# A change to a kernel

A Trainium2 kernel in Tile for eight cores. Each change is traced through the code before it is run; then its result is given, and at the end why.

## The inputs

From the reference program:

~~~python
kernel_name = 'mk_adj_preln_d1_adj_r2_1e0d8c'
_drawn_inputs = setup_float32
def setup_float32(seed: int=0):
    np.random.seed(seed)
    _w = jnp.asarray
    def _rec_inputs():
        import jax
        import jax.numpy as jnp
        _gk = jax.random.key(0)
        x = -0.0005207 + 1.001 * jax.random.normal(jax.random.fold_in(_gk, 1), (3327, 256), jnp.float32)
        _a = jax.random.bernoulli(jax.random.fold_in(_gk, 2), 0.00961827, (3327, 3327))
        _a = jnp.logical_or(_a, jnp.eye(3327, dtype=bool))
        _af = _a.astype(jnp.float32)
        _af = _af * jax.random.uniform(jax.random.fold_in(_gk, 3), (3327, 3327), jnp.float32, 0.05, 1)
        adj = _af
        return (x, adj)
    x, adj = _rec_inputs()
    def _L0_gnn_setup():
        import jax, jax.numpy as jnp
        import numpy as np
        N, D_IN, D_ATTN, STEPS, P_NUC, TAU = (2048, 256, 64, 2, 0.9, 1.0)
        LN_EPS = 1e-05
        def _xavier(key, shape):
            fan_in, fan_out = (shape[-2], shape[-1])
            lim = np.sqrt(6.0 / (fan_in + fan_out))
            return jax.random.uniform(key, shape, jnp.float32, -lim, lim)
        def _adj_from_feats(Xa, W1, W2, W3):
            Q = Xa @ W1
            K = Xa @ W3
            logits = Q @ W2 @ K.T / TAU
            idx = jnp.argsort(-logits, axis=1)
            vals = jnp.take_along_axis(logits, idx, axis=1)
            csum = jnp.cumsum(jax.nn.softmax(vals, axis=1), axis=1)
            k_i = jnp.sum(csum < P_NUC, axis=1) + 1
            ranks = jnp.arange(logits.shape[1])[None, :]
            keep_sorted = ranks < k_i[:, None]
            inv = jnp.argsort(idx, axis=1)
            keep = jnp.take_along_axis(keep_sorted, inv, axis=1)
            masked = jnp.where(keep, logits, -jnp.inf)
            return jax.nn.softmax(masked, axis=1)
        key = jax.random.key(0)
        ks = jax.random.split(key, 9)
        return {'X': jax.random.normal(ks[0], (N, D_IN), jnp.float32), 'S': jax.random.uniform(ks[1], (N, N), jnp.float32), 'W1': _xavier(ks[2], (D_IN, D_ATTN)), 'W2': _xavier(ks[3], (D_ATTN, D_ATTN)), 'W3': _xavier(ks[4], (D_IN, D_ATTN)), 'U1': _xavier(ks[5], (STEPS, D_IN, D_IN)), 'U2': _xavier(ks[6], (STEPS, D_IN, D_IN)), 'U3': _xavier(ks[7], (STEPS, D_IN, D_IN)), 'gamma': jnp.ones((D_IN,), jnp.float32), 'beta': jnp.zeros((D_IN,), jnp.float32)}
    _L0_gnn_all = _L0_gnn_setup()
    _L0_gnn_in = {k: v for k, v in _L0_gnn_all.items() if k in ('W1', 'W2', 'W3', 'U1', 'U2', 'U3', 'gamma', 'beta')}
    del _L0_gnn_all
    return {'x': x, 'adj': adj, 'L0_gnn_W1': _L0_gnn_in['W1'], 'L0_gnn_W2': _L0_gnn_in['W2'], 'L0_gnn_W3': _L0_gnn_in['W3'], 'L0_gnn_U1': _L0_gnn_in['U1'], 'L0_gnn_U2': _L0_gnn_in['U2'], 'L0_gnn_U3': _L0_gnn_in['U3'], 'L0_gnn_gamma': _L0_gnn_in['gamma'], 'L0_gnn_beta': _L0_gnn_in['beta']}
def setup_float32(seed=0):
    import zlib
    import numpy as np
    out = dict(_drawn_inputs(seed))
    spreads = {'L0_gnn_gamma': (1.0, 0.2), 'L0_gnn_beta': (0.0, 0.1)}
    factors = {}
    for name, (base, spread) in spreads.items():
        noise = np.random.default_rng([zlib.crc32(name.encode()), seed]).standard_normal(out[name].shape)
        drawn = base * np.exp(spread * noise) if base else spread * noise
        out[name] = jnp.asarray(drawn.astype(out[name].dtype))
    for name, factor in factors.items():
        out[name] = (out[name] * factor).astype(out[name].dtype)
    return out
def setup_inputs():
    return {k: jnp.asarray(v).astype(jnp.bfloat16) for k, v in setup_float32(0).items()}
~~~

## The kernel

This version passes the check below.

~~~python
import numpy as np
import concourse.bass as bass
from concourse import mybir
from concourse.masks import make_identity
A = mybir.AluOpType
F = mybir.ActivationFunctionType
AX = mybir.AxisListType
BF = mybir.dt.bfloat16
F16 = mybir.dt.float16
F32 = mybir.dt.float32
U32 = mybir.dt.uint32
N = 3327
NP = 3328
OWN = 416
QW = 832
D = 256
DA = 64
EPS = 1e-5
PN = 0.9
ROUNDS = 8
FA = 512
NB = 26
PIECES = ((2, 0, 13), (2, 13, 13), (3, 0, 26))
CH1, CH2 = 5120, 4096
WSCALE = 16384.0
LOGSCALE = 14 * float(np.log(2.0))
GROUPS = [list(range(8))]
QT = [(0, 128), (128, 128), (256, 128), (384, 32)]
def input_shard_spec():
    return {}
def kernel(tc, ins, outs):
    nc = tc.nc
    out = outs[0]
    x, adj = ins["x"], ins["adj"]
    W1, W2, W3 = ins["L0_gnn_W1"], ins["L0_gnn_W2"], ins["L0_gnn_W3"]
    U1, U2, U3 = ins["L0_gnn_U1"], ins["L0_gnn_U2"], ins["L0_gnn_U3"]
    gam, bet = ins["L0_gnn_gamma"], ins["L0_gnn_beta"]
    V, S, G, PE = nc.vector, nc.scalar, nc.gpsimd, nc.tensor
    flag_np = np.ones((8, 32), np.float32)
    flag_np[7, 31] = 0.0
    flags = nc.inline_tensor(flag_np, name="rowflags")
    gm_np = (np.arange(128)[:, None] % 32 == np.arange(128)[None, :] % 32).astype(np.float32)
    gmat = nc.inline_tensor(gm_np, name="gmat")
    pid = nc.sync.partition_id()
    row0 = pid * OWN
    last = nc.s_assert_le(pid * OWN + (OWN - 1) - (pid // 7), N - 1)
    with tc.sbuf_pool(name="c", bufs=1) as cp, \
         tc.sbuf_pool(name="big", bufs=1) as bp, \
         tc.sbuf_pool(name="wt", bufs=2) as wp, \
         tc.sbuf_pool(name="w", bufs=3) as sp, \
         tc.psum_pool(name="psl", bufs=2) as pl, \
         tc.psum_pool(name="pss", bufs=2) as ps, \
         tc.psum_pool(name="psa", bufs=2) as pa:
        one1 = cp.tile([1, 1], F32, name="one1")
        V.memset(one1[:], 1.0)
        warm = cp.tile([1, 1], F32, name="warm")
        S.activation(warm[:], one1[:], F.Exp)
        xo = cp.tile([128, 4, D], BF, name="xo")
        nc.sync.dma_start(out=xo[:, 0:3, :], in_=x[bass.ds(row0, 384), :].rearrange("(t p) f -> p t f", p=128))
        nc.sync.dma_start(out=xo[0:31, 3, :], in_=x[bass.ds(row0 + 384, 31), :])
        nc.sync.dma_start(out=xo[31:32, 3, :], in_=x[bass.ds(last, 1), :])
        w1 = cp.tile([128, 2, DA], BF, name="w1")
        w3 = cp.tile([128, 2, 2, DA], BF, name="w3")
        w2 = cp.tile([DA, 2, DA], BF, name="w2")
        for i in range(2):
            nc.scalar.dma_start(out=w3[:, :, i, :], in_=W3[:, :].rearrange("(k p) f -> p k f", p=128))
        nc.scalar.dma_start(out=w1[:], in_=W1[:, :].rearrange("(k p) f -> p k f", p=128))
        for i in range(2):
            nc.scalar.dma_start(out=w2[:, i, :], in_=W2[:, :])
        So = bp.tile([128, 4, NP], BF, name="So", tag="big1")
        V.memset(So[:, :, N:NP], 0.0)
        for t in range(3):
            nc.sync.dma_start(out=So[:, t, 0:N], in_=adj[bass.ds(row0 + 128 * t, 128), :])
        nc.sync.dma_start(out=So[0:31, 3, 0:N], in_=adj[bass.ds(row0 + 384, 31), :])
        nc.sync.dma_start(out=So[31:32, 3, 0:N], in_=adj[bass.ds(last, 1), :])
        flag = cp.tile([32, 1], F32, name="flag")
        nc.sync.dma_start(out=flag[:], in_=flags[bass.ds(pid, 1), :].rearrange("a p -> p a"))
        gm = cp.tile([128, 128], F32, name="gm")
        nc.sync.dma_start(out=gm[:], in_=gmat[:, :])
        u12 = cp.tile([128, 2, 2, 2, D], BF, name="u12")
        for i, U in enumerate((U1, U2)):
            for s in range(2):
                nc.sync.dma_start(out=u12[:, s, :, i, :], in_=U[s, :, :].rearrange("(k p) f -> p k f", p=128))
        u3 = cp.tile([128, 2, 2, D], BF, name="u3")
        nc.sync.dma_start(out=u3[:], in_=U3[:, :, :].rearrange("s (k p) f -> p s k f", p=128))
        gb = cp.tile([128, 2, D], BF, name="gb")
        nc.sync.dma_start(out=gb[:, 0, :], in_=gam[:].partition_broadcast(128))
        nc.sync.dma_start(out=gb[:, 1, :], in_=bet[:].partition_broadcast(128))
        idb = cp.tile([128, 128], BF, name="idb")
        idf = cp.tile([128, 128], F32, name="idf")
        make_identity(nc, idf[:])
        V.tensor_copy(idb[:], idf[:])
        idh = cp.tile([128, 128], F16, name="idh")
        G.tensor_copy(idh[:], idf[:])
        gmh = cp.tile([128, 128], F16, name="gmh")
        G.tensor_copy(gmh[:], gm[:])
        onesb = cp.tile([128, 1], BF, name="onesb")
        V.memset(onesb[:], 1.0)
        mhalf = cp.tile([128, 4], F32, name="mhalf")
        V.memset(mhalf[:], -0.5)
        snd = cp.tile([128, 4, D], BF, name="snd")
        def ln_stats(src, n):
            st = sp.tile([128, 6], F32, name="lnst")
            mv = sp.tile([128, 2], F32, name="lnmv")
            rs = sp.tile([128, 2], F32, name="lnrs")
            V.bn_stats(st[:n], src)
            V.bn_aggr(mv[:n], st[:n])
            V.tensor_scalar(rs[:n, 0:1], mv[:n, 1:2], EPS, None, A.add)
            G.tensor_tensor(rs[:n, 0:1], rs[:n, 0:1], mhalf[:n, 0:1], A.pow)
            return mv, rs
        mv4 = cp.tile([128, 4, 2], F32, name="mv4")
        V.memset(mv4[:], 1.0)
        rs4 = cp.tile([128, 2, 4], F32, name="rs4")
        for t, (o, n) in enumerate(QT):
            st = sp.tile([128, 6], F32, name="lnst")
            V.bn_stats(st[:n], xo[:n, t, :])
            V.bn_aggr(mv4[:n, t, :], st[:n])
        V.tensor_scalar(rs4[:, 0, :], mv4[:, :, 1], EPS, None, A.add)
        G.tensor_tensor(rs4[:, 0, :], rs4[:, 0, :], mhalf[:], A.pow)
        V.scalar_tensor_tensor(rs4[:, 1, :], mv4[:, :, 0], -1.0, rs4[:, 0, :], A.mult, A.mult)
        for t, (o, n) in enumerate(QT):
            if t % 2 == 0:
                S.activation(snd[:n, t, :], xo[:n, t, :], F.Relu, bias=rs4[:n, 1, t:t + 1], scale=rs4[:n, 0, t:t + 1])
            else:
                V.tensor_scalar(snd[:n, t, :], xo[:n, t, :], rs4[:n, 0, t:t + 1], rs4[:n, 1, t:t + 1], A.mult, A.add)
                V.tensor_scalar(snd[:n, t, :], snd[:n, t, :], 0.0, None, A.max)
        def transpose_feat(src, dst, pool=ps, tag="s"):
            for k in range(2):
                p = pool.tile([128, OWN], BF, name="ptr", tag=tag)
                for t, (o, n) in enumerate(QT):
                    PE.transpose(p[:, o:o + n], src(t, n)[:, 128 * k:128 * (k + 1)], idb[:n, :n])
                V.tensor_copy(dst[:, k, :], p[:])
        hT = cp.tile([128, 2, OWN], BF, name="hT")
        transpose_feat(lambda t, n: snd[:n, t, :], hT)
        def proj_k(src, sfx):
            pk = ps.tile([128, OWN], F32, name="pk", tag="s")
            for k in range(2):
                PE.matmul(pk[:], w3[:, k, :, :].rearrange("p a f -> p (a f)"), src[:, k, :], start=(k == 0), stop=(k == 1))
            kT = cp.tile([128, OWN], BF, name="kT" + sfx)
            V.tensor_copy(kT[:], pk[:])
            return kT
        def proj_q(src, sfx):
            pq = ps.tile([DA, OWN], F32, name="pq", tag="s")
            for k in range(2):
                PE.matmul(pq[:], w1[:, k, :], src[:, k, :], start=(k == 0), stop=(k == 1))
            qT = sp.tile([DA, OWN], BF, name="qT")
            S.activation(qT[:], pq[:], F.Copy)
            pq2 = ps.tile([128, OWN], F32, name="pq2", tag="s")
            PE.matmul(pq2[:], w2[:].rearrange("p a f -> p (a f)"), qT[:], start=True, stop=True)
            q2T = cp.tile([128, OWN], BF, name="q2T" + sfx)
            S.activation(q2T[:], pq2[:], F.Copy)
            return q2T
        def gather_rows(src, w, sfx, shared, sems, cc):
            main, tail = shared
            inc = cc.remote_dma_broadcast_einops(main[:], src[:, 0:3, :], remote_sem=sems[0], repeat="R p t f -> S p R t f")
            cc.remote_dma_broadcast_einops(tail[:], src[0:32, 3, :], remote_sem=sems[1], repeat="R p f -> S p R f")
        def merge_tail(tail, dst):
            for g in range(4):
                eng = nc.sync
                eng.dma_start(out=dst[32 * g:32 * g + 32, :, :], in_=tail[:].rearrange("p (h g) f -> p g h f", g=4)[:, g, :, :])
        def blocks(main, tail):
            for b in range(NB):
                yield b, (main[:, b // 3, b % 3, :] if b < 24 else tail[:, b - 24, :])
        kT = proj_k(hT, "0")
        KT0 = cp.tile([128, 8, OWN], BF, name="KT0", tag="KT")
        HG = bp.tile([128, 8, 3, D], BF, name="HG", tag="HG")
        HGs = bp.tile([32, 8, D], BF, name="HGs", tag="HGs")
        HGt = bp.tile([128, 2, D], BF, name="HGt", tag="HGt")
        with tc.collective(replica_groups=GROUPS, shared_outs=[KT0[:], HG[:], HGs[:]], sems=3) as cc:
            s = cc.sems
            cc.remote_dma_broadcast_einops(KT0[:], kT[:], remote_sem=s[0], repeat="R p f -> S p R f")
            gather_rows(snd, D, "h", (HG, HGs), s[1:], cc)
            cc.wait_inc(s[0], 16, acquire=[KT0[:]])
            cc.wait_inc(s[1], 16, acquire=[HG[:]])
            cc.wait_inc(s[2], 16, acquire=[HGs[:]])
        merge_tail(HGs, HGt)
        q2T0 = proj_q(hT, "0")
        E = bp.tile([128, 3, NP], F16, name="E")
        ED = bp.tile([128, QW], F16, name="ED")
        V.memset(E[:, :, N:NP], 0.0)
        V.memset(ED[96:128, QW - 1:QW], 0.0)
        pend = []
        WAIT = "wait"
        class Side:
            def __init__(self, gen):
                self.gen, self.stop = gen, False
            def run(self, budget):
                while budget > 0 and not self.stop:
                    c = next(self.gen, None)
                    if c is None:
                        return
                    if c == WAIT:
                        self.stop = len(pend) > 0 or self.fresh
                    else:
                        budget -= c
            def flush(self, limit):
                self.fresh = len(pend) > 0
                for _ in range(min(limit, len(pend))):
                    pend.pop(0)()
            def next_round(self):
                self.fresh = False
                self.stop = len(pend) > 0 and self.stop
            def finish(self):
                self.next_round()
                while True:
                    self.flush(99)
                    self.fresh = self.stop = False
                    c = next(self.gen, None)
                    if c is None:
                        break
                self.flush(99)
        def attention(q2T, KTg, sfx, side):
            KTf = KTg[:].rearrange("p r f -> p (r f)")
            def t_(shape, name, dt=F32):
                return cp.tile(shape, dt, name=name + sfx, tag=name)
            nmx, T, cst = t_([128, 4], "nmx"), t_([128, 4], "T"), t_([128, 4], "cst")
            lh, tlo = t_([128, 2, 2, 4], "lh"), t_([128, 4], "tlo")
            curs = [t_([128, 3, 4], "cur0"), t_([128, 3, 4], "cur1")]
            ths = [t_([128, 2, 2, 4], "th0"), t_([128, 2, 2, 4], "th1")]
            f2 = t_([128, 4], "f2")
            yc, m1, m2 = t_([128, 4], "yc"), t_([128, 4], "m1"), t_([128, 4], "m2")
            dC, dG, rc = t_([128, 2, 4], "dC"), t_([128, 2, 4], "dG"), t_([128, 2, 2, 4], "rc")
            ok, nok, ge, okl = (t_([128, 4], nm, U32) for nm in ("ok", "nok", "ge", "okl"))
            pd = t_([128, 2], "pd")
            ja = wp.tile([128, NP], F16, name="ja" + sfx, tag="ja", bufs=1)
            jp = wp.tile([128, 2, QW], F16, name="jp" + sfx, tag="jp", bufs=1)
            jm = wp.tile([128, NP], F16, name="jm" + sfx, tag="W")
            jv = wp.tile([128, NP], F16, name="jv" + sfx, tag="jv", bufs=1)
            t0 = [t_([128, 2], "t0%d" % t) for t in range(4)]
            V.memset(f2[:], 0.0)
            V.memset(yc[:], 0.0)
            def logit(p, o, n, a, b, h, g=0):
                PE.matmul(p, q2T[64 * h:64 * h + 64, o:o + n], KTf[64 * h:64 * h + 64, a:b],
                          start=True, stop=True, tile_position=(64 * h, 32 * g))
            def logits_d():
                p = pl.tile([128, 1024], F32, name="plog", tag="L")
                for g in range(4):
                    for h, (a, b) in enumerate(((0, 512), (512, QW))):
                        logit(p[32 * g:32 * g + 32, a:b], 384, 32, g * QW + a, g * QW + b, h, g)
                return p
            PM = [(c, min(c + 512, N)) for c in range(0, N, 512)]
            PX = [(0, FA), (FA, 1024), (1024, 2048), (2048, 3072), (3072, N)]
            def row_max(t):
                m7 = sp.tile([128, 8], F32, name="m7")
                for i, (a, b) in enumerate(PM):
                    pool, tag = ((ps, "s"), (pa, "a"))[i // 2 % 2]
                    pm = pool.tile([128, 512], F32, name="pmx", tag=tag)
                    logit(pm[:, 0:b - a], QT[t][0], 128, a, b, i % 2)
                    V.tensor_reduce(m7[:, i:i + 1], pm[:, 0:b - a], AX.X, A.max)
                V.tensor_reduce(nmx[:, t:t + 1], m7[:, 0:len(PM)], AX.X, A.max)
                V.tensor_scalar(nmx[:, t:t + 1], nmx[:, t:t + 1], -1.0, LOGSCALE, A.mult, A.add)
            def row_exp(t):
                t4 = sp.tile([128, 5], F32, name="t4")
                for i, (a, b) in enumerate(PX):
                    p = pl.tile([128, 1024], F32, name="plog", tag="L")
                    for h, c in enumerate(range(a, b, 512)):
                        e = min(c + 512, b)
                        logit(p[:, c - a:e - a], QT[t][0], 128, c, e, h)
                    S.activation(E[:, t, a:b], p[:, 0:b - a], F.Exp, bias=nmx[:, t:t + 1], accum_out=t4[:, i:i + 1])
                V.tensor_reduce(T[:, t:t + 1], t4[:], AX.X, A.add)
                if t == 2:
                    V.tensor_reduce(yc[:, 2:3], t4[:, 1:5], AX.X, A.add)
            def first_pivot(t):
                V.tensor_scalar(t0[t][:, 0:1], T[:, t:t + 1], 1.0 / N, None, A.mult)
                V.tensor_scalar(t0[t][:, 1:2], T[:, t:t + 1], -1.0 / N, None, A.mult)
            row_max(0)
            p = logits_d()
            md = sp.tile([128, 1], F32, name="md")
            V.tensor_reduce(md[:], p[:, 0:QW], AX.X, A.max)
            row_max(1)
            pt = ps.tile([1, 128], F32, name="pmt", tag="s")
            PE.matmul(pt[:], md[:], idf[:], start=True, stop=True)
            mr = sp.tile([1, 4, 32], F32, name="mr")
            V.tensor_reduce(mr[:, 0, :], pt[:].rearrange("o (g r) -> o r g", g=4), AX.X, A.max)
            V.tensor_copy(mr[:, 1:4, :], mr[:, 0:1, :].to_broadcast([1, 3, 32]))
            row_exp(0)
            row_max(2)
            pt2 = ps.tile([128, 1], F32, name="pmt2", tag="s")
            PE.matmul(pt2[:], mr[:].rearrange("o g r -> o (g r)"), one1[:], start=True, stop=True)
            V.tensor_scalar(nmx[:, 3:4], pt2[:], -1.0, LOGSCALE, A.mult, A.add)
            first_pivot(0)
            row_exp(1)
            first_pivot(1)
            p = logits_d()
            td = sp.tile([128, 2], F32, name="td")
            V.memset(td[:], 0.0)
            S.activation(ED[:, 0:QW - 1], p[:, 0:QW - 1], F.Exp, bias=nmx[:, 3:4], accum_out=td[:, 0:1])
            S.activation(ED[0:96, QW - 1:QW], p[0:96, QW - 1:QW], F.Exp, bias=nmx[0:96, 3:4], accum_out=td[0:96, 1:2])
            pt = ps.tile([128, 2], F32, name="ptd", tag="s")
            PE.matmul(pt[:], gm[:], td[:], start=True, stop=True)
            V.tensor_reduce(T[:, 3:4], pt[:], AX.X, A.add)
            first_pivot(3)
            row_exp(2)
            first_pivot(2)
            def first_bracket():
                V.tensor_scalar(ths[0][:, 0, 0, :], T[:], 1.0 / N, None, A.mult)
                V.tensor_scalar(ths[0][:, 1, 0, :], T[:], -1.0 / N, None, A.mult)
                V.tensor_scalar(cst[:], T[:], PN, None, A.mult)
                V.tensor_tensor(yc[:], yc[:], cst[:], A.subtract)
                V.tensor_scalar(lh[:, 0, 0, :], T[:], 1.0 - PN, None, A.mult)
                V.memset(lh[:, 0, 1, :], float(N))
                V.memset(tlo[:], 0.0)
                V.tensor_scalar(lh[:, 1, 0, :], T[:], -PN, None, A.mult)
                V.memset(lh[:, 1, 1, :], 0.0)
            def narrow(cur, tp):
                V.copy_predicated(lh[:, 0, :, :], okl[:].unsqueeze(1).to_broadcast([128, 2, 4]), cur[:, 0:2, :])
                V.copy_predicated(tlo[:], okl[:], tp)
            def one_round(r):
                cur, th, nth = curs[r % 2], ths[r % 2], ths[(r + 1) % 2]
                tp, tn = th[:, 0, 0, :], th[:, 1, 0, :]
                C, f = cur[:, 1, :], cur[:, 2, :]
                pv = t0[2][:, 0:1] if r == 0 else tp[:, 2:3]
                tps = [t0[t][:, 0:1] if r == 0 else tp[:, t:t + 1] for t in range(4)]
                tns = [t0[t][:, 1:2] if r == 0 else tn[:, t:t + 1] for t in range(4)]
                pfc = ps.tile([128, 128], F32, name="pfc", tag="s")
                pfd = ps.tile([128, 2, 104], F32, name="pfd", tag="s")
                def fold(dst, ident, m, w, n):
                    for c in range(0, w, n):
                        PE.matmul(dst, ident[:], m[:, c:c + n], start=(c == 0), stop=(c + n == w))
                G.tensor_scalar(jp[:, 0, :], ED[:], tps[3], None, A.is_ge)
                G.tensor_scalar(jp[:, 1, :], ED[:], tps[3], 0.0, A.subtract, A.max)
                def folds():
                    side.next_round()
                    if not r:
                        side.run(CH1)
                    fold(pfc[:], idh, jm[:], NP, 128)
                    fold(pfd[:, 0, :], gmh, jp[:, 0, :], QW, 104)
                    if r:
                        side.run(CH1)
                    fold(pfd[:, 1, :], gmh, jp[:, 1, :], QW, 104)
                def mask_c():
                    V.tensor_scalar(jm[:], E[:, 2, :], tps[2], None, A.is_ge)
                def dve_c():
                    V.tensor_scalar(jv[:, FA:NP], E[:, 2, FA:NP], tps[2], 0.0, A.min, A.add, accum_out=f2[:, 2:3])
                def dve(t):
                    V.tensor_scalar(jv[:], E[:, t, :], tps[t], 0.0, A.is_ge, A.add, accum_out=C[:, t:t + 1])
                for t in range(2):
                    S.activation(ja[:], E[:, t, :], F.Relu, bias=tns[t], accum_out=f[:, t:t + 1])
                S.activation(ja[:, 0:FA], E[:, 2, 0:FA], F.Relu, bias=tns[2], accum_out=f[:, 2:3])
                def pause():
                    side.flush(4 if r == ROUNDS - 2 else 2)
                    side.run(CH2)
                if r:
                    mask_c()
                    folds()
                    pause()
                    narrow(curs[(r + 1) % 2], nth_prev[0])
                    dve(0)
                    V.tensor_tensor(ge[:], tp, tlo[:], A.is_ge)
                    dve(1)
                    dve_c()
                    V.tensor_reduce(C[:, 2:3], pfc[:], AX.X, A.add)
                else:
                    dve(0)
                    dve(1)
                    mask_c()
                    folds()
                    pause()
                    first_bracket()
                    V.tensor_tensor(ge[:], tp, tlo[:], A.is_ge)
                    dve_c()
                    V.tensor_reduce(C[:, 2:3], pfc[:], AX.X, A.add)
                V.tensor_tensor(m2[:], yc[:], f2[:], A.subtract)
                V.tensor_reduce(cur[:, 1:3, 3], pfd[:], AX.X, A.add)
                V.tensor_tensor(m1[:], C, tp, A.mult)
                V.scalar_tensor_tensor(dC[:], lh[:, :, 1, :], 1e-3, C.unsqueeze(1).to_broadcast([128, 2, 4]), A.add, A.subtract)
                V.tensor_tensor(m2[:], m2[:], f, A.add)
                V.reciprocal(rc[:, 0, :, :], dC[:])
                V.tensor_tensor(cur[:, 0, :], m1[:], m2[:], A.add)
                V.tensor_scalar(rc[:, 1, :, :], rc[:, 0, :, :], -1.0, None, A.mult)
                V.tensor_tensor(dG[:], lh[:, :, 0, :], cur[:, 0:1, :].to_broadcast([128, 2, 4]), A.subtract)
                V.tensor_scalar(ok[:], cur[:, 0, :], 0.0, None, A.is_ge)
                V.tensor_tensor(nth[:].rearrange("p s c f -> p s (c f)"), rc[:].rearrange("p s c f -> p s (c f)"),
                                dG[:].rearrange("p c f -> p (c f)").unsqueeze(1).to_broadcast([128, 2, 8]), A.mult)
                V.tensor_scalar(nok[:], cur[:, 0, :], 0.0, None, A.is_lt)
                V.tensor_tensor(okl[:], ok[:], ge[:], A.mult)
                V.copy_predicated(nth[:, :, 0, :], ok[:].unsqueeze(1).to_broadcast([128, 2, 4]), nth[:, :, 1, :])
                V.copy_predicated(lh[:, 1, :, :], nok[:].unsqueeze(1).to_broadcast([128, 2, 4]), cur[:, 0:2, :])
                nth_prev[0] = tp
                return cur, tp, nth
            nth_prev = [None]
            for r in range(ROUNDS - 1):
                order = {mybir.EngineType.PE, mybir.EngineType.Activation}
                if r:
                    order.add(mybir.EngineType.DVE)
                with tc.manual_schedule(engines=order):
                    cur, tp, nth = one_round(r)
            prev = (cur, tp)
            tp, tn = nth[:, 0, 0, :], nth[:, 1, 0, :]
            fts = [t_([128, 4], "ft%d" % t) for t in range(4)]
            oks = [t_([128, 1], "ok%d" % t, U32) for t in range(4)]
            def count(t):
                ft = fts[t]
                tpt, tnt = tp[:, t:t + 1], tn[:, t:t + 1]
                src, w = (E[:, t, :], NP) if t < 3 else (ED[:], QW)
                dst = pd if t == 3 else ft
                S.activation(ja[:, 0:w], src, F.Relu, bias=tnt, accum_out=dst[:, 1:2])
                V.tensor_scalar(jv[:, 0:w], src, tpt, 0.0, A.is_ge, A.add, accum_out=dst[:, 0:1])
                if t == 3:
                    narrow(*prev)
                    V.tensor_tensor(ge[:], tp, tlo[:], A.is_ge)
                    pdr = ps.tile([128, 2], F32, name="pdr", tag="s")
                    PE.matmul(pdr[:], gm[:], pd[:], start=True, stop=True)
                    V.tensor_copy(ft[:, 0:2], pdr[:])
            def fin(t):
                ft, okt = fts[t], oks[t]
                c, f, g = ft[:, 0:1], ft[:, 1:2], ft[:, 2:3]
                tpt, lt, lg = tp[:, t:t + 1], tlo[:, t:t + 1], lh[:, 0, 0, t:t + 1]
                V.scalar_tensor_tensor(g, c, tpt, f, A.mult, A.add)
                V.tensor_tensor(g, g, cst[:, t:t + 1], A.subtract)
                V.scalar_tensor_tensor(okt[:], g, 0.0, ge[:, t:t + 1], A.is_ge, A.mult)
                V.copy_predicated(lg, okt[:], g)
                V.copy_predicated(lt, okt[:], tpt)
                V.tensor_scalar(ft[:, 3:4], lg, cst[:, t:t + 1], 1.0 / WSCALE, A.add, A.mult)
                V.reciprocal(ft[:, 3:4], ft[:, 3:4])
                return lt, ft[:, 3:4], jv
            return count, fin
        def s_cols(v, b):
            if b < 24:
                return [(slice(0, 128), v[:, b // 3, 128 * (b % 3):128 * (b % 3) + 128])]
            return [(slice(32 * g, 32 * g + 32), v[:, 4 * (b - 24) + g, 384:416]) for g in range(4)]
        def weighted(last, sfx, after):
            WT = bp.tile([128, NB, OWN], BF, name="WT" + sfx, tag="big1")
            count, fin = last
            count(3)
            for t in (3, 0, 1, 2):
                o, n = QT[t]
                if t != 2:
                    count((t + 1) % 4)
                tlo, rw, M = fin(t)
                W = wp.tile([128, NP], BF, name="W", tag="W")
                src, w = (E[:, t, :], NP) if t < 3 else (ED[:], QW)
                cuts = (0, 1248, NP) if t == 0 else (0, w)
                for c0, c1 in zip(cuts, cuts[1:]):
                    V.tensor_scalar(M[:, c0:c1], src[:, c0:c1], tlo, rw, A.is_ge, A.mult)
                    V.tensor_tensor(W[:, c0:c1], M[:, c0:c1], src[:, c0:c1], A.mult)
                Wv = W[:, 0:w].rearrange("p (r c) -> p r c", c=OWN)
                if t < 3:
                    for c in range(0, NB, 8):
                        nb = min(8, NB - c)
                        pool, tag = ((ps, "s"), (pa, "a"))[(c // 8) % 2]
                        p = pool.tile([128, 8, 128], BF, name="ptw", tag=tag)
                        for b in range(c, c + nb):
                            for q, cols in s_cols(Wv, b):
                                PE.transpose(p[q, b - c, :], cols, idb[:])
                        if c == 24:
                            V.tensor_copy(WT[:, c:c + nb, o:o + 128], p[:, 0:nb, :])
                        else:
                            S.activation(WT[:, c:c + nb, o:o + 128], p[:, 0:nb, :], F.Copy)
                else:
                    p = ps.tile([128, 8, 128], BF, name="ptw", tag="s")
                    for j in range(6):
                        PE.transpose(p[:, j, :], Wv[:, j // 3, 128 * (j % 3):128 * (j % 3) + 128], idb[:])
                    p2 = pa.tile([128, 2, 32], F32, name="ptwd", tag="a")
                    for r in range(8):
                        q = 32 * (r % 4)
                        PE.matmul(p2[q:q + 32, r // 4, :], Wv[:, r % 2, 384:416],
                                  idb[:, 32 * (r // 2):32 * (r // 2) + 32], start=True, stop=True, tile_position=(0, q))
                    V.tensor_copy(WT[:, 0:24, o:o + 32].rearrange("p (g j) c -> p g j c", g=4),
                                  p[:, 0:6, :].rearrange("p j (g c) -> p g j c", g=4))
                    V.tensor_copy(WT[:, 24:26, o:o + 32], p2[:])
                after(t, WT)
        V.tensor_scalar(So[0:32, 3, :], So[0:32, 3, :], flag[:], None, A.mult)
        Sov = So[:].rearrange("p t (r c) -> p t r c", c=OWN)
        ST = bp.tile([128, NB, OWN], BF, name="ST")
        def s_transpose(p, t, b0, nb, idt):
            n = QT[t][1]
            for b in range(b0, b0 + nb):
                for q, cols in s_cols(Sov[:n, t, :, :], b):
                    PE.transpose(p[q, b - b0, 0:n], cols, idt[:n, :n])
        def s_early(t):
            for i, b0 in enumerate(range(0, NB, 8)):
                nb = min(8, NB - b0)
                p = pa.tile([128, 8, 128], BF, name="pts", tag="a")
                s_transpose(p, t, b0, nb, idb)
                o, n = QT[t]
                if i % 2:
                    S.activation(ST[:, b0:b0 + nb, o:o + n], p[:, 0:nb, :], F.Copy)
                else:
                    V.tensor_copy(ST[:, b0:b0 + nb, o:o + n], p[:, 0:nb, :])
        def evac(dst, src, scale=1.0):
            S.activation(dst, src, F.Identity, scale=scale)
        SXT = cp.tile([128, 2, OWN], BF, name="SXT")
        def s_first():
            for t, b0, nb in PIECES:
                o, n = QT[t]
                if t < 3:
                    p = pl.tile([128, 16, 128], BF, name="pts4", tag="L")
                else:
                    p = pa.tile([128, NB, 32], BF, name="pts3", tag="a")
                for b in range(b0, b0 + nb):
                    for q, cols in s_cols(Sov[:n, t, :, :], b):
                        PE.transpose(p[q, b - b0, 0:n], cols, idb[:n, :n])
                    yield n
                pend.append(lambda t=t, o=o, n=n, b0=b0, nb=nb, p=p: evac(ST[:, b0:b0 + nb, o:o + n], p[:, 0:nb, 0:n]))
            pcs = pa.tile([128, 8, 4], F32, name="pcs", tag="a")
            for r in range(8):
                for t in range(4):
                    cn = QT[t][1]
                    for qt, (o, n) in enumerate(QT):
                        PE.matmul(pcs[:cn, r, t:t + 1], So[:n, qt, r * OWN + QT[t][0]:r * OWN + QT[t][0] + cn], onesb[:n, :],
                                  start=(qt == 0), stop=(qt == 3))
                    yield 300
            cs = cp.tile([128, 8, 4], F32, name="cs")
            V.memset(cs[:], 0.0)
            pend.append(lambda: evac(cs[:, :, 0:3], pcs[:, :, 0:3]))
            pend.append(lambda: evac(cs[0:32, :, 3:4], pcs[0:32, :, 3:4]))
            yield WAIT
            csg = cp.tile([128, 8, 4], F32, name="csg")
            with tc.collective(replica_groups=GROUPS, shared_outs=[csg[:]], sems=1) as cc:
                (s0,) = cc.sems
                cc.remote_dma_broadcast_einops(csg[:], cs[:], remote_sem=s0, rearrange="R p S t -> S p R t")
                cc.wait_inc(s0, 16, acquire=[csg[:]])
            V.memset(rden[:, 0, :], 1.0)
            ps0 = []
            for fk in range(2):
                p = pl.tile([128, OWN], F32, name="psx", tag="L")
                PE.matmul(p[:], idb[:], hT[:, fk, :], start=True, stop=False)
                yield OWN
                for b, rhs in blocks(HG, HGt):
                    PE.matmul(p[:], rhs[:, 128 * fk:128 * fk + 128], ST[:, b, :], start=False, stop=(b == NB - 1))
                    yield OWN
                pend.append(lambda fk=fk, p=p: evac(SXT[:, fk, :], p[:]))
            p = pa.tile([128, 4], F32, name="prs", tag="a")
            for qt, (o, n) in enumerate(QT):
                for b in range(NB):
                    PE.matmul(p[:n, qt:qt + 1], ST[:, b, o:o + n], onesb[:], start=(b == 0), stop=(b == NB - 1))
                    yield 80
            pend.append(lambda: evac(rden[:, 0, 0:3], p[:, 0:3]))
            pend.append(lambda: evac(rden[0:32, 0, 3:4], p[0:32, 3:4]))
            yield WAIT
            G.tensor_tensor(csg[:, 0:4, :], csg[:, 0:4, :], csg[:, 4:8, :], A.add)
            G.tensor_tensor(csg[:, 0:2, :], csg[:, 0:2, :], csg[:, 2:4, :], A.add)
            G.tensor_tensor(rden[:, 1, :], csg[:, 0, :], csg[:, 1, :], A.add)
            rdf = rden[:].rearrange("p a b -> p (a b)")
            G.tensor_scalar(rdf, rdf, 1.0, 1e-12, A.add, A.max)
            G.tensor_tensor(rdf, rdf, mone[:], A.pow)
            for t, (o, n) in enumerate(QT):
                p = (pl if t % 2 else pa).tile([128, 2, D], F32, name="pvv", tag="La"[1 - t % 2])
                for k in range(2):
                    PE.matmul(p[:n], SXT[:, k, o:o + n], u12[:, 1, k, :, :], start=(k == 0), stop=(k == 1))
                    yield 512
                for i in range(2):
                    pend.append(lambda t=t, n=n, i=i, p=p: evac(vv[:n, t, i, :], p[:n, i, :], rden[:n, i, t:t + 1]))
            yield WAIT
            vvf = vv[:].rearrange("p t i f -> p t (i f)")
            with tc.collective(replica_groups=GROUPS, shared_outs=[VG[:], VGs[:]], sems=2) as cc:
                s = cc.sems
                gather_rows(vvf, 2 * D, "v", (VG, VGs), s, cc)
                cc.wait_inc(s[0], 16, acquire=[VG[:]])
                cc.wait_inc(s[1], 16, acquire=[VGs[:]])
            merge_tail(VGs, VGt)
        def add_scaled(qt, n, p, i):
            tmp = sp.tile([128, D], F32, name="tmpv")
            evac(tmp[:n], p[:n, i, :], rden[:n, i, qt:qt + 1])
            G.tensor_tensor(Y[:n, qt, :], tmp[:n], Y[:n, qt, :], A.add)
        def s_second():
            for qt, (o, n) in enumerate(QT):
                p = pa.tile([128, 2, D], F32, name="psv", tag="a")
                PE.matmul(p[:n], idb[:n, :n], vv[:n, qt, :, :], start=True, stop=False)
                yield 512
                for k in range(2):
                    PE.matmul(p[:n], SXT[:, k, o:o + n], u12[:, 0, k, :, :], start=False, stop=False)
                    yield 512
                for b, rhs in blocks(VG, VGt):
                    PE.matmul(p[:n], ST[:, b, o:o + n], rhs, start=False, stop=(b == NB - 1))
                    yield 512
                for i in range(2):
                    pend.append(lambda qt=qt, n=n, p=p, i=i: add_scaled(qt, n, p, i))
                G.tensor_tensor(xb[:n, qt, :], xo[:n, qt, :], gb[:n, 1, :], A.add)
        mone = cp.tile([128, 8], F32, name="mone")
        V.memset(mone[:], -1.0)
        rden = cp.tile([128, 2, 4], F32, name="rden")
        vv = cp.tile([128, 4, 2, D], BF, name="vv")
        VG = bp.tile([128, 8, 3, 2 * D], BF, name="VG", tag="VG")
        VGs = bp.tile([32, 8, 2 * D], BF, name="VGs", tag="VGs")
        VGt = bp.tile([128, 2, 2 * D], BF, name="VGt", tag="VGt")
        Y = cp.tile([128, 4, D], F32, name="Y")
        xb = cp.tile([128, 4, D], F32, name="xb")
        s_early(0)
        s_early(1)
        with tc.high_priority():
            side0 = Side(s_first())
            fin0 = attention(q2T0, KT0, "s0", side0)
        side0.finish()
        with tc.high_priority():
            aT = cp.tile([128, 2, OWN], BF, name="aT")
            def after0(t, WT):
                if t not in (1, 2):
                    return
                c0, c1 = (0, 256) if t == 1 else (256, OWN)
                p = pl.tile([128, 2, 512], F32, name="pat", tag="L")
                for fk in range(2):
                    for b, rhs in blocks(HG, HGt):
                        PE.matmul(p[:, fk, c0:c1], rhs[:, 128 * fk:128 * fk + 128], WT[:, b, c0:c1],
                                  start=(b == 0), stop=(b == NB - 1))
                for fk in range(2):
                    if fk:
                        V.tensor_scalar(aT[:, fk, c0:c1], p[:, fk, c0:c1], 1.0 / WSCALE, None, A.mult)
                    else:
                        S.activation(aT[:, fk, c0:c1], p[:, fk, c0:c1], F.Copy, scale=1.0 / WSCALE)
            weighted(fin0, "s0", after0)
            kT1 = proj_k(aT, "1")
            v3 = cp.tile([128, 4, D], BF, name="v3")
            for t, (o, n) in enumerate(QT):
                p = ps.tile([128, D], F32, name="pv3", tag="s")
                for k in range(2):
                    PE.matmul(p[:n], aT[:, k, o:o + n], u3[:, 1, k, :], start=(k == 0), stop=(k == 1))
                S.activation(v3[:n, t, :], p[:n], F.Copy)
            KT1 = cp.tile([128, 8, OWN], BF, name="KT1", tag="KT")
            V3G = bp.tile([128, 8, 3, D], BF, name="V3G", tag="HG")
            V3Gs = bp.tile([32, 8, D], BF, name="V3Gs", tag="HGs")
            V3Gt = bp.tile([128, 2, D], BF, name="V3Gt", tag="HGt")
            with tc.collective(replica_groups=GROUPS, shared_outs=[KT1[:], V3G[:], V3Gs[:]], sems=3) as cc:
                s = cc.sems
                cc.remote_dma_broadcast_einops(KT1[:], kT1[:], remote_sem=s[0], repeat="R p f -> S p R f")
                gather_rows(v3, D, "v3", (V3G, V3Gs), s[1:], cc)
                cc.wait_inc(s[0], 16, acquire=[KT1[:]])
                cc.wait_inc(s[1], 16, acquire=[V3G[:]])
                cc.wait_inc(s[2], 16, acquire=[V3Gs[:]])
            merge_tail(V3Gs, V3Gt)
            q2T1 = proj_q(aT, "1")
            for qt, (o, n) in enumerate(QT):
                p = ps.tile([128, D], F32, name="pya", tag="s")
                for k in range(2):
                    PE.matmul(p[:n], aT[:, k, o:o + n], u3[:, 0, k, :], start=(k == 0), stop=(k == 1))
                V.tensor_tensor(Y[:n, qt, :], p[:n], snd[:n, qt, :], A.add)
        with tc.high_priority():
            side1 = Side(s_second())
            fin1 = attention(q2T1, KT1, "s1", side1)
        side1.finish()
        fin = cp.tile([128, 4, D], BF, name="fin")
        FG = bp.tile([128, 8, 3, D], BF, name="FG", tag="VG")
        FGs = bp.tile([32, 8, D], BF, name="FGs", tag="VGs")
        def store(rows, n, src):
            nc.sync.dma_start(out=out[0:7 * OWN, :].rearrange("(r c) f -> c r f", c=OWN)[rows:rows + n, :, :], in_=src[:, 0:7, :])
            k = min(n, N - 7 * OWN - rows)
            nc.scalar.dma_start(out=out[7 * OWN + rows:7 * OWN + rows + k, :], in_=src[0:k, 7, :])
        def after1(qt, WT):
            o, n = QT[qt]
            dst = FG[:, :, qt, :] if qt < 3 else FGs[:]
            pm = pl.tile([128, D], F32, name="pxa", tag="L")
            for b, rhs in blocks(V3G, V3Gt):
                PE.matmul(pm[:n], WT[:, b, o:o + n], rhs, start=(b == 0), stop=(b == NB - 1))
            y = sp.tile([128, D], F32, name="yf")
            if qt == 2:
                V.scalar_tensor_tensor(y[:n], pm[:n], 1.0 / WSCALE, Y[:n, qt, :], A.mult, A.add)
                mv, rs = ln_stats(y[:n], n)
                V.scalar_tensor_tensor(y[:n], y[:n], mv[:n, 0:1], gb[:n, 0, :], A.subtract, A.mult)
                V.scalar_tensor_tensor(fin[:n, qt, :], y[:n], rs[:n, 0:1], xb[:n, qt, :], A.mult, A.add)
            else:
                S.activation(y[:n], pm[:n], F.Copy, scale=1.0 / WSCALE)
                G.tensor_tensor(y[:n], y[:n], Y[:n, qt, :], A.add)
                st = sp.tile([128, 6], F32, name="lnst")
                mv = sp.tile([128, 2], F32, name="lnmv")
                rs = sp.tile([128, 2], F32, name="lnrs")
                V.bn_stats(st[:n], y[:n])
                V.bn_aggr(mv[:n], st[:n])
                G.tensor_scalar(rs[:n, 0:1], mv[:n, 1:2], EPS, None, A.add)
                G.tensor_tensor(rs[:n, 0:1], rs[:n, 0:1], mhalf[:n, 0:1], A.pow)
                G.tensor_scalar(y[:n], y[:n], mv[:n, 0:1], rs[:n, 0:1], A.subtract, A.mult)
                G.tensor_tensor(y[:n], y[:n], gb[:n, 0, :], A.mult)
                G.tensor_tensor(fin[:n, qt, :], y[:n], xb[:n, qt, :], A.add)
            with tc.collective(replica_groups=GROUPS, shared_outs=[dst], sems=1) as cc:
                (s0,) = cc.sems
                cc.remote_dma_broadcast_einops(dst, fin[:n, qt, :], remote_sem=s0, repeat="R p f -> S p R f")
                cc.wait_inc(s0, 16, acquire=[dst])
            store(o, n, dst)
        weighted(fin1, "s1", after1)
~~~

## The check

Each version is built for the chip and then run in the instruction-level simulator with its race detector on. The run must end, and the outputs must be finite and agree with the reference within bounds. A version can fail by a data race, a semaphore race, a deadlock, NaN or inf, wrong values, a read of memory that it has not written, or a refusal by the build. The simulator fills memory that was never written with NaN and refuses most reads of bytes that still belong to an earlier tile. Tile gives a tile its slot at its first write; tiles of one tag take their slots in the order in which the code first writes them, while other ready work may be reordered; a deadlock over slots is found when the kernel is built.

## Change 1, to the kernel above

~~~diff
--- before.py
+++ after.py
@@ -240,58 +240,79 @@
                 return p
             PM = [(c, min(c + 512, N)) for c in range(0, N, 512)]
             PX = [(0, FA), (FA, 1024), (1024, 2048), (2048, 3072), (3072, N)]
-            def row_max(t):
-                m7 = sp.tile([128, 8], F32, name="m7")
-                for i, (a, b) in enumerate(PM):
+            def first_pivot(t):
+                V.tensor_scalar(t0[t][:, 0:1], T[:, t:t + 1], 1.0 / N, None, A.mult)
+                V.tensor_scalar(t0[t][:, 1:2], T[:, t:t + 1], -1.0 / N, None, A.mult)
+            def logits_phase():
+                steps = []
+                def at(time, fn, *args):
+                    steps.append((time, len(steps), fn, args))
+                m7s = [sp.tile([128, 8], F32, name="m7") for t in range(3)]
+                t4s = [cp.tile([128, 5], F32, name="t4%d" % t + sfx, tag="t4%d" % t) for t in range(3)]
+                md = sp.tile([128, 1], F32, name="md")
+                mr = sp.tile([1, 4, 32], F32, name="mr")
+                td = sp.tile([128, 2], F32, name="td")
+                def max_piece(t, i):
+                    a, b = PM[i]
                     pool, tag = ((ps, "s"), (pa, "a"))[i // 2 % 2]
                     pm = pool.tile([128, 512], F32, name="pmx", tag=tag)
                     logit(pm[:, 0:b - a], QT[t][0], 128, a, b, i % 2)
-                    V.tensor_reduce(m7[:, i:i + 1], pm[:, 0:b - a], AX.X, A.max)
-                V.tensor_reduce(nmx[:, t:t + 1], m7[:, 0:len(PM)], AX.X, A.max)
-                V.tensor_scalar(nmx[:, t:t + 1], nmx[:, t:t + 1], -1.0, LOGSCALE, A.mult, A.add)
-            def row_exp(t):
-                t4 = sp.tile([128, 5], F32, name="t4")
-                for i, (a, b) in enumerate(PX):
+                    V.tensor_reduce(m7s[t][:, i:i + 1], pm[:, 0:b - a], AX.X, A.max)
+                def max_end(t):
+                    V.tensor_reduce(nmx[:, t:t + 1], m7s[t][:, 0:len(PM)], AX.X, A.max)
+                    V.tensor_scalar(nmx[:, t:t + 1], nmx[:, t:t + 1], -1.0, LOGSCALE, A.mult, A.add)
+                def max_d():
+                    p = logits_d()
+                    V.tensor_reduce(md[:], p[:, 0:QW], AX.X, A.max)
+                def max_d2():
+                    pt = ps.tile([1, 128], F32, name="pmt", tag="s")
+                    PE.matmul(pt[:], md[:], idf[:], start=True, stop=True)
+                    V.tensor_reduce(mr[:, 0, :], pt[:].rearrange("o (g r) -> o r g", g=4), AX.X, A.max)
+                    V.tensor_copy(mr[:, 1:4, :], mr[:, 0:1, :].to_broadcast([1, 3, 32]))
+                def max_d3():
+                    pt2 = ps.tile([128, 1], F32, name="pmt2", tag="s")
+                    PE.matmul(pt2[:], mr[:].rearrange("o g r -> o (g r)"), one1[:], start=True, stop=True)
+                    V.tensor_scalar(nmx[:, 3:4], pt2[:], -1.0, LOGSCALE, A.mult, A.add)
+                def exp_piece(t, i):
+                    a, b = PX[i]
                     p = pl.tile([128, 1024], F32, name="plog", tag="L")
                     for h, c in enumerate(range(a, b, 512)):
-                        e = min(c + 512, b)
-                        logit(p[:, c - a:e - a], QT[t][0], 128, c, e, h)
-                    S.activation(E[:, t, a:b], p[:, 0:b - a], F.Exp, bias=nmx[:, t:t + 1], accum_out=t4[:, i:i + 1])
-                V.tensor_reduce(T[:, t:t + 1], t4[:], AX.X, A.add)
-                if t == 2:
-                    V.tensor_reduce(yc[:, 2:3], t4[:, 1:5], AX.X, A.add)
-            def first_pivot(t):
-                V.tensor_scalar(t0[t][:, 0:1], T[:, t:t + 1], 1.0 / N, None, A.mult)
-                V.tensor_scalar(t0[t][:, 1:2], T[:, t:t + 1], -1.0 / N, None, A.mult)
-            row_max(0)
-            p = logits_d()
-            md = sp.tile([128, 1], F32, name="md")
-            V.tensor_reduce(md[:], p[:, 0:QW], AX.X, A.max)
-            row_max(1)
-            pt = ps.tile([1, 128], F32, name="pmt", tag="s")
-            PE.matmul(pt[:], md[:], idf[:], start=True, stop=True)
-            mr = sp.tile([1, 4, 32], F32, name="mr")
-            V.tensor_reduce(mr[:, 0, :], pt[:].rearrange("o (g r) -> o r g", g=4), AX.X, A.max)
-            V.tensor_copy(mr[:, 1:4, :], mr[:, 0:1, :].to_broadcast([1, 3, 32]))
-            row_exp(0)
-            row_max(2)
-            pt2 = ps.tile([128, 1], F32, name="pmt2", tag="s")
-            PE.matmul(pt2[:], mr[:].rearrange("o g r -> o (g r)"), one1[:], start=True, stop=True)
-            V.tensor_scalar(nmx[:, 3:4], pt2[:], -1.0, LOGSCALE, A.mult, A.add)
-            first_pivot(0)
-            row_exp(1)
-            first_pivot(1)
-            p = logits_d()
-            td = sp.tile([128, 2], F32, name="td")
-            V.memset(td[:], 0.0)
-            S.activation(ED[:, 0:QW - 1], p[:, 0:QW - 1], F.Exp, bias=nmx[:, 3:4], accum_out=td[:, 0:1])
-            S.activation(ED[0:96, QW - 1:QW], p[0:96, QW - 1:QW], F.Exp, bias=nmx[0:96, 3:4], accum_out=td[0:96, 1:2])
-            pt = ps.tile([128, 2], F32, name="ptd", tag="s")
-            PE.matmul(pt[:], gm[:], td[:], start=True, stop=True)
-            V.tensor_reduce(T[:, 3:4], pt[:], AX.X, A.add)
-            first_pivot(3)
-            row_exp(2)
-            first_pivot(2)
+                        q = min(c + 512, b)
+                        logit(p[:, c - a:q - a], QT[t][0], 128, c, q, h)
+                    S.activation(E[:, t, a:b], p[:, 0:b - a], F.Exp, bias=nmx[:, t:t + 1], accum_out=t4s[t][:, i:i + 1])
+                def exp_end(t):
+                    V.tensor_reduce(T[:, t:t + 1], t4s[t][:, 0:len(PX)], AX.X, A.add)
+                    if t == 2:
+                        V.tensor_reduce(yc[:, 2:3], t4s[t][:, 1:len(PX)], AX.X, A.add)
+                    first_pivot(t)
+                def exp_d():
+                    p = logits_d()
+                    S.activation(ED[:, 0:QW - 1], p[:, 0:QW - 1], F.Exp, bias=nmx[:, 3:4], accum_out=td[:, 0:1])
+                    S.activation(ED[0:96, QW - 1:QW], p[0:96, QW - 1:QW], F.Exp, bias=nmx[0:96, 3:4], accum_out=td[0:96, 1:2])
+                def exp_d2():
+                    pt = ps.tile([128, 2], F32, name="ptd", tag="s")
+                    PE.matmul(pt[:], gm[:], td[:], start=True, stop=True)
+                    V.tensor_reduce(T[:, 3:4], pt[:], AX.X, A.add)
+                    first_pivot(3)
+                V.memset(td[:], 0.0)
+                for t, m, x in ((0, 0.0, 4.5), (1, 5.4, 9.9), (2, 9.9, 14.4)):
+                    for i in range(len(PM)):
+                        at(m + 0.6 * i, max_piece, t, i)
+                    at(m + 4.2, max_end, t)
+                    for i, (a, b) in enumerate(PX):
+                        at(x + 1e-3 * a, exp_piece, t, i)
+                    at(x + 3.8, exp_end, t)
+                at(4.4, max_d)
+                at(6.3, max_d2)
+                at(7.5, max_d3)
+                at(8.0, exp_d)
+                at(10.3, exp_d2)
+                at(14.3, dve_0, 0)
+                at(14.35, dve_0, 1)
+                for _, _, fn, args in sorted(steps, key=lambda s: s[:2]):
+                    fn(*args)
+            def dve_0(t):
+                V.tensor_scalar(jv[:], E[:, t, :], t0[t][:, 0:1], 0.0, A.is_ge, A.add, accum_out=curs[0][:, 1, t:t + 1])
             def first_bracket():
                 V.tensor_scalar(ths[0][:, 0, 0, :], T[:], 1.0 / N, None, A.mult)
                 V.tensor_scalar(ths[0][:, 1, 0, :], T[:], -1.0 / N, None, A.mult)
@@ -312,7 +333,7 @@
                 pv = t0[2][:, 0:1] if r == 0 else tp[:, 2:3]
                 tps = [t0[t][:, 0:1] if r == 0 else tp[:, t:t + 1] for t in range(4)]
                 tns = [t0[t][:, 1:2] if r == 0 else tn[:, t:t + 1] for t in range(4)]
-                pfc = ps.tile([128, 128], F32, name="pfc", tag="s")
+                pfc = ps.tile([128, 2, 128], F32, name="pfc", tag="s")
                 pfd = ps.tile([128, 2, 104], F32, name="pfd", tag="s")
                 def fold(dst, ident, m, w, n):
                     for c in range(0, w, n):
@@ -323,7 +344,7 @@
                     side.next_round()
                     if not r:
                         side.run(CH1)
-                    fold(pfc[:], idh, jm[:], NP, 128)
+                    fold(pfc[:, 0, :], idh, jm[:], NP, 128)
                     fold(pfd[:, 0, :], gmh, jp[:, 0, :], QW, 104)
                     if r:
                         side.run(CH1)
@@ -334,7 +355,7 @@
                     V.tensor_scalar(jv[:, FA:NP], E[:, 2, FA:NP], tps[2], 0.0, A.min, A.add, accum_out=f2[:, 2:3])
                 def dve(t):
                     V.tensor_scalar(jv[:], E[:, t, :], tps[t], 0.0, A.is_ge, A.add, accum_out=C[:, t:t + 1])
-                for t in range(2):
+                for t in range(2 if r else 1):
                     S.activation(ja[:], E[:, t, :], F.Relu, bias=tns[t], accum_out=f[:, t:t + 1])
                 S.activation(ja[:, 0:FA], E[:, 2, 0:FA], F.Relu, bias=tns[2], accum_out=f[:, 2:3])
                 def pause():
@@ -349,17 +370,19 @@
                     V.tensor_tensor(ge[:], tp, tlo[:], A.is_ge)
                     dve(1)
                     dve_c()
-                    V.tensor_reduce(C[:, 2:3], pfc[:], AX.X, A.add)
+                    V.tensor_reduce(C[:, 2:3], pfc[:, 0, :], AX.X, A.add)
                 else:
-                    dve(0)
-                    dve(1)
                     mask_c()
+                    jb = wp.tile([128, NP], F16, name="jb" + sfx, tag="W")
+                    V.tensor_scalar(jb[:], E[:, 1, :], tps[1], 0.0, A.subtract, A.max)
                     folds()
+                    fold(pfc[:, 1, :], idh, jb[:], NP, 128)
                     pause()
                     first_bracket()
                     V.tensor_tensor(ge[:], tp, tlo[:], A.is_ge)
                     dve_c()
-                    V.tensor_reduce(C[:, 2:3], pfc[:], AX.X, A.add)
+                    V.tensor_reduce(C[:, 2:3], pfc[:, 0, :], AX.X, A.add)
+                    V.tensor_reduce(f[:, 1:2], pfc[:, 1, :], AX.X, A.add)
                 V.tensor_tensor(m2[:], yc[:], f2[:], A.subtract)
                 V.tensor_reduce(cur[:, 1:3, 3], pfd[:], AX.X, A.add)
                 V.tensor_tensor(m1[:], C, tp, A.mult)
@@ -380,10 +403,9 @@
                 return cur, tp, nth
             nth_prev = [None]
             for r in range(ROUNDS - 1):
-                order = {mybir.EngineType.PE, mybir.EngineType.Activation}
-                if r:
-                    order.add(mybir.EngineType.DVE)
-                with tc.manual_schedule(engines=order):
+                with tc.manual_schedule(engines={mybir.EngineType.PE, mybir.EngineType.Activation, mybir.EngineType.DVE}):
+                    if not r:
+                        logits_phase()
                     cur, tp, nth = one_round(r)
             prev = (cur, tp)
             tp, tn = nth[:, 0, 0, :], nth[:, 1, 0, :]
~~~

### Trace

1. The diff, hunk by hunk.
 - `row_max`, `row_exp` and the straight-line code become closures queued by `at(...)` in `logits_phase` and run in time order. It touches `nmx`, `T`, `yc`, `E`, `ED`, three `m7` tiles (pool `sp`, 3 slots), `t4` tiles moved to `cp` with tags `t40` to `t42`, and PSUM tags "L", "s", "a".
 - `dve_0` writes `curs[0][:, 1, t]` and `jv`.
 - `pfc` grows to `[128, 2, 128]`; its readers and writers use `[:, 0, :]`.
 - Round 0 on ACT drops the Relu for t = 1. A new `jb` tile, tag "W", is folded into `pfc[:, 1, :]` and reduced into `f[:, 1:2]`.
 - Every round's `manual_schedule` now orders DVE as well, and round 0's block contains `logits_phase`.

2. The sorted order by hand, since a consumer placed before its producer would read unwritten bytes.
 - `PM` has 7 pieces, so `max_piece(0, i)` runs at 0.0 to 3.6, and `max_end(0)` at 4.2. `max_d` is at 4.4.
 - `exp_piece(0, i)` follows at 4.5, 5.012, 5.524, 6.548, 7.572, and `exp_end(0)` at 8.3.
 - `max_piece(1, i)` is at 5.4 to 9.0 and `max_end(1)` at 9.6; `exp_piece(1, i)` runs 9.9 to 12.972, and `exp_end(1)` at 13.7.
 - `max_piece(2, i)` is at 9.9 to 13.5, `max_end(2)` at 14.1, exps at 14.4 to 17.472, `exp_end(2)` at 18.2.
 - D rows: `max_d2` 6.3, `max_d3` 7.5, `exp_d` 8.0, `exp_d2` 10.3.
 Each `nmx` column precedes its exp, and each `T` column follows its last piece. The tie at 9.9 is settled by `len(steps)`, and those two steps share no data. The order is sound.

3. `dve_0` at 14.3 and 14.35: do `t0[0]`, `t0[1]`, `E[:, 0]` and `E[:, 1]` exist by then? `first_pivot(0)` ran inside 8.3 and `first_pivot(1)` inside 13.7. Columns N to NP come from `V.memset(E[:, :, N:NP], 0.0)`. The function is defined after `logits_phase` but before the loop calls it, so the closure resolves. At r = 0, `cur = curs[0]` and `C = cur[:, 1, :]`, so the counts land in the columns formerly written by `dve(0)` and `dve(1)`.

4. Tile slots for small tiles. Three `m7` tiles are live together in 3 slots and are first written in order 0, 1, 2; the second attention's set waits for reductions issued long before. `t4%d` has one slot per tag, and the s1 copy waits for `exp_end` of s0. The tag names `t40` and `t00` differ. The space added in `cp` replaces the three slots removed from `sp`, so growth is negligible.

5. PSUM slots under three fixed orders: can PE wait for a slot whose reader is behind it? "L" has 2 slots of two banks. `max_d` takes one and its DVE reduction is emitted at the same step. `exp_piece(0, 0)` takes the other; `exp_piece(0, 1)` needs the first back, whose reader comes earlier in the DVE list. A middle case is `exp_d` at 8.0, after `exp_piece(0, 4)`; it waits on `exp_piece(0, 3)`, earlier on ACT. The last, `exp_piece(2, 4)`, waits on `exp_piece(2, 2)`. Each step allocates, fills and evacuates before the next step, so every wait points backwards.
 Tags "s" and "a" behave alike: `max_piece` uses s, s, a, a, s, s, a, with `pmt`, `pmt2` and `ptd` each consumed in their own step. The `s_early` tiles of tag "a" come earlier in code and their readers do not depend on the attention. No cycle appears.

6. Bank safety within the pieces. `logit` alternates row tiles h = 0 and 1. In `exp_piece` the two halves of 512 fp32 fill separate banks; in `max_piece` each tile is its own bank; `logits_d` puts h = 0 in columns 0 to 511 and h = 1 in 512 to 831. The Trainium skill's PSUM page warns that different row tiles may not write one bank at once. Reuse of a bank by the other row tile comes only after a DVE or ACT read, which Tile waits for.

7. Round 0's two groups in `pfc`. The tile is 2 x 128 x 4 = 1024 bytes, inside one bank. `fold(pfc[:, 0, :], ...)` runs 26 matmuls, start on c = 0 and stop on c = 3200. Only then, after `folds()`, does `fold(pfc[:, 1, :], idh, jb[:], NP, 128)` issue its own start. Does that start spoil the first sum? The same PSUM page states that `first_mm` clears written bits over the bank, not data, and the first group is finished by then. `pfd` holds its own bank. In r > 0 only `[:, 0, :]` is written and read. Both halves survive.

8. Value of `f[:, 1:2]`. Formerly ACT summed Relu(E - t). Now `jb` is max(E[:, 1] - t, 0), the identity fold adds the 26 column blocks, and the reduction adds 128 columns. Padding gives max(0 - t, 0) = 0. With exponents scaled to about 2^14, fp16 does not overflow, and its rounding affects only a first pivot of an eight-round search. The reduction precedes `V.tensor_tensor(m2[:], m2[:], f, A.add)`. The other columns are written: f0 and f2 by ACT, f3 by the `pfd` reduction. C2 comes from `pfc[:, 0, :]`. Nothing is stale or missing.

9. `jb` in tag "W" with two slots. `jm` is first written by `mask_c()`, then `jb`; both live during folds, so both slots are held. `jb` is free after its fold, and `jm` stays until round 6. The s0 `W` tiles follow in `weighted`, are read by PE transposes, and only then come `jm` and `jb` of s1. No third holder is required before a release, so this closes.

10. Side work inside DVE-ordered round 0. `side.run(CH1)` emits transposes of 1664, 1664 and 832 units, then four `pcs` steps (960 left, 300 each). The two "L" tiles and two "a" tiles fit after the logits tiles drain. `pause` flushes two evacuations to ACT, then the run emits the rest and `V.memset(cs[:], 0.0)`, which depends on nothing later. At `yield WAIT` it stops with pending evacuations. In s1 the generator holds one "a" tile in round 0. `jp` on GPSIMD needs only `ED` and `t0[3]`, set at 10.3, so PE's `pfd` folds do not wait on a later DVE step.

11. Operand rules. `jb` is an SBUF to SBUF `tensor_scalar` with fp32 pointer scalar, as legal as `jm`; the fold is fp16 by fp16 into fp32; the reductions take one PSUM input; GPSIMD touches no PSUM.

12. Weighing. The riskiest additions are the full DVE order around PSUM slot reuse and the second group in `pfc`. The first closes because every step evacuates its tile before a later step reuses it; the second because `[:, 0, :]` has stopped before the new start. No fault remains, apart from some uncertainty about how the builder interleaves outside work with the ordered block. The forecast is a pass.

Verdict before the run: it passes the check (chance of passing: 84 in 100).

### Result

The version passed the check.

## Why change 1 passed

A near version deadlocked:

~~~text
concourse.bass_interp.DeadlockException: Deadlock detected!
Tile f2s1_1913 (needed by I-1933, InstMemset from kernel.py::230) is waiting for a slot of tag 'f2' of pool 'c' (bufs=1); all of that tag's slots are held by f2s0_362.
Tile ycs1_1914 (needed by I-1934, InstMemset from kernel.py::231) is waiting for a slot of tag 'yc' of pool 'c' (bufs=1); all of that tag's slots are held by ycs0_363.
Tile pfb_696 (needed by I-697, InstMatmult from kernel.py::340) is waiting for a slot of tag 'a' of pool 'psa' (bufs=2); all of that tag's slots are held by pcs_637, pts3_604.
If the tiles on a line above must be live at the same time, raise bufs= for their tag or give some of them another tag.
[cut]
~~~

From that version to this one:

~~~diff
--- before.py
+++ after.py
@@ -334,5 +334,5 @@
                 tps = [t0[t][:, 0:1] if r == 0 else tp[:, t:t + 1] for t in range(4)]
                 tns = [t0[t][:, 1:2] if r == 0 else tn[:, t:t + 1] for t in range(4)]
-                pfc = ps.tile([128, 128], F32, name="pfc", tag="s")
+                pfc = ps.tile([128, 2, 128], F32, name="pfc", tag="s")
                 pfd = ps.tile([128, 2, 104], F32, name="pfd", tag="s")
                 def fold(dst, ident, m, w, n):
@@ -345,5 +345,5 @@
                     if not r:
                         side.run(CH1)
-                    fold(pfc[:], idh, jm[:], NP, 128)
+                    fold(pfc[:, 0, :], idh, jm[:], NP, 128)
                     fold(pfd[:, 0, :], gmh, jp[:, 0, :], QW, 104)
                     if r:
@@ -371,5 +371,5 @@
                     dve(1)
                     dve_c()
-                    V.tensor_reduce(C[:, 2:3], pfc[:], AX.X, A.add)
+                    V.tensor_reduce(C[:, 2:3], pfc[:, 0, :], AX.X, A.add)
                 else:
                     mask_c()
@@ -377,12 +377,11 @@
                     V.tensor_scalar(jb[:], E[:, 1, :], tps[1], 0.0, A.subtract, A.max)
                     folds()
-                    pfb = pa.tile([128, 128], F32, name="pfb", tag="a")
-                    fold(pfb[:], idh, jb[:], NP, 128)
+                    fold(pfc[:, 1, :], idh, jb[:], NP, 128)
                     pause()
                     first_bracket()
                     V.tensor_tensor(ge[:], tp, tlo[:], A.is_ge)
                     dve_c()
-                    V.tensor_reduce(C[:, 2:3], pfc[:], AX.X, A.add)
-                    V.tensor_reduce(f[:, 1:2], pfb[:], AX.X, A.add)
+                    V.tensor_reduce(C[:, 2:3], pfc[:, 0, :], AX.X, A.add)
+                    V.tensor_reduce(f[:, 1:2], pfc[:, 1, :], AX.X, A.add)
                 V.tensor_tensor(m2[:], yc[:], f2[:], A.subtract)
                 V.tensor_reduce(cur[:, 1:3, 3], pfd[:], AX.X, A.add)
~~~

The place most likely to break was round 0, where `fold(pfc[:, 1, :], idh, jb[:], NP, 128)` follows `folds()`. Inside `folds()`, `side.run(CH1)` has a budget of 5120. The three transpose pieces take 1664 + 1664 + 832 = 4160, so `s_first` goes on to allocate `pcs`. Both slots of tag "a" are then held, by `pts3` and `pcs`. The evacuation of `pts3` is third in `pend`; round 0's `pause()` flushes two, so it is emitted only in round 1.

The near version asked for a third "a" tile there. The message says so: `pfb_696` waits for tag 'a' of pool 'psa', held by `pcs_637` and `pts3_604`. In round 1 that evacuation stands in ACT's order behind the Relu passes, whose bias is the pivot that round 0 computes; that pivot needs `f[:, 1:2]`, read from `pfb`. So the slot is freed only by work that waits on `pfb`. The `f2s1` and `ycs1` lines are likely consequences.

The line that prevents this is `pfc = ps.tile([128, 2, 128], F32, name="pfc", tag="s")`. No third tile is needed: `pfc` and `pfd` fill the two "s" slots, and the side work of `s_first` takes none of that tag. The wider `pfc` is 1024 bytes, within one 2 KiB bank. Its two groups share that bank in sequence; the PSUM skill page says a new `first_mm` clears bits, not data.

On a chip. No chip run of this version is shown, and a pass in the simulator leaves that open.

The trace in hindsight. Steps 5, 7 and 10 carried the forecast: slot reuse, the second group in `pfc`, and the two "a" tiles of the side work. None said that a third "a" tile in round 0 would have closed a cycle, so the risk was only partly named.

Step 10 is false in "then the run emits the rest and `V.memset(cs[:], 0.0)`". `pcs` has 32 steps of 300. Four run under CH1 and 14 under CH2, so 14 remain; the memset and `yield WAIT` come in round 1.

Step 8 is false in "affects only a first pivot": round 0's `cur` can also enter `lh` through `copy_predicated`.

Step 4 is false in "Three `m7` tiles are live together". By step 2's own times `max_end(0)` at 4.2 precedes `max_piece(1, 0)` at 5.4, and `max_end(1)` at 9.6 precedes `max_piece(2, 0)` at 9.9, so each is read for the last time before the next is first written. The three slots suffice either way.

The result settles step 12's doubt about outside work interleaving, for this build.

To carry over. When a change adds a PSUM tile inside an engine-ordered round that also runs generator side work, count which slots of that tag the side work still holds there, and in which round their queued evacuations are flushed.
